# A change to a kernel

A Trainium2 kernel in Tile. Each change is traced through the code before it is run; then its result is given, and at the end why.

## The reference

~~~python
import numpy as np
import jax
import jax.numpy as jnp
def _softmax(x, axis=-1):
    return jax.nn.softmax(x, axis=axis)
def _gelu(x):
    return jax.nn.gelu(x, approximate=True)
def _silu(x):
    return jax.nn.silu(x)
def _sigmoid(x):
    return jax.nn.sigmoid(x)
def _layernorm(x, axis=-1, eps=1e-05):
    m = jnp.mean(x, axis=axis, keepdims=True)
    v = jnp.var(x, axis=axis, keepdims=True)
    return (x - m) / jnp.sqrt(v + eps)
def _scatter_add(tgt, idx, src, axis=0):
    return tgt.at[idx].add(src)
def _segment_sum(src, seg, n):
    return jax.ops.segment_sum(src, seg, n)
kernel_name = 'mk_seq_postln_d1_jaxref_r8_abd0ee'
def setup_inputs(seed: int=0):
    np.random.seed(seed)
    _w = jnp.asarray
    def _L0_attn_setup():
        import jax, jax.numpy as jnp
        import numpy as np
        MAX_WAVELENGTH = 10000.0
        NEG_INF = -1000000000.0
        def apply_rope(x):
            S, D = (x.shape[1], x.shape[-1])
            inv_freq = 1.0 / MAX_WAVELENGTH ** (jnp.arange(0, D, 2, dtype=jnp.float32) / D)
            t = jnp.arange(S, dtype=jnp.float32)[:, None] * inv_freq[None, :]
            emb = jnp.concatenate([t, t], axis=-1)
            cos = jnp.cos(emb)[None, :, None, :].astype(x.dtype)
            sin = jnp.sin(emb)[None, :, None, :].astype(x.dtype)
            x1, x2 = jnp.split(x, 2, axis=-1)
            rotated = jnp.concatenate([-x2, x1], axis=-1)
            return x * cos + rotated * sin
        key = jax.random.key(seed)
        k1, k2, k3 = jax.random.split(key, 3)
        B, S, dim = (2, 256, 128)
        x = jax.random.normal(k1, (B, S, dim), dtype=jnp.float32)
        w_qkv = jax.random.normal(k2, (dim, 3 * dim), dtype=jnp.float32) * dim ** (-0.5)
        w_proj = jax.random.normal(k3, (dim, dim), dtype=jnp.float32) * dim ** (-0.5)
        b_proj = jnp.zeros((dim,), dtype=jnp.float32)
        return {'x': x, 'w_qkv': w_qkv, 'w_proj': w_proj, 'b_proj': b_proj}
    _L0_attn_in = _L0_attn_setup()
    def _L0_ffn_setup():
        import jax, jax.numpy as jnp
        import numpy as np
        N_EMBD = 128
        NUM_EXPERTS = 8
        TOP_K = 2
        D_FF = 4 * N_EMBD
        B, S = (4, 256)
        key = jax.random.key(seed)
        ks = jax.random.split(key, 7)
        scale = lambda fan_in: 1.0 / np.sqrt(fan_in)
        x = jax.random.normal(ks[0], (B, S, N_EMBD), dtype=jnp.float32)
        W_router = jax.random.normal(ks[1], (N_EMBD, NUM_EXPERTS), dtype=jnp.float32) * scale(N_EMBD)
        b_router = jnp.zeros((NUM_EXPERTS,), dtype=jnp.float32)
        W1 = jax.random.normal(ks[2], (NUM_EXPERTS, N_EMBD, D_FF), dtype=jnp.float32) * scale(N_EMBD)
        b1 = jnp.zeros((NUM_EXPERTS, D_FF), dtype=jnp.float32)
        W2 = jax.random.normal(ks[3], (NUM_EXPERTS, D_FF, N_EMBD), dtype=jnp.float32) * scale(D_FF)
        b2 = jnpp = jnp.zeros((NUM_EXPERTS, N_EMBD), dtype=jnp.float32)
        return {'x': x, 'W_router': W_router, 'b_router': b_router, 'W1': W1, 'b1': b1, 'W2': W2, 'b2': b2}
    _L0_ffn_in = _L0_ffn_setup()
    _d = {'L0_attn_x': _L0_attn_in['x'], 'L0_attn_w_qkv': _L0_attn_in['w_qkv'], 'L0_attn_w_proj': _L0_attn_in['w_proj'], 'L0_attn_b_proj': _L0_attn_in['b_proj'], 'L0_ffn_W_router': _L0_ffn_in['W_router'], 'L0_ffn_b_router': _L0_ffn_in['b_router'], 'L0_ffn_W1': _L0_ffn_in['W1'], 'L0_ffn_b1': _L0_ffn_in['b1'], 'L0_ffn_W2': _L0_ffn_in['W2'], 'L0_ffn_b2': _L0_ffn_in['b2']}
    _x0 = _d['L0_attn_x']
    _d['L0_attn_x'] = jax.random.normal(jax.random.fold_in(jax.random.key(seed), 1), (16, 256, 128), dtype=_x0.dtype)
    del _x0
    return _d
def reference(L0_attn_x, L0_attn_w_qkv, L0_attn_w_proj, L0_attn_b_proj, L0_ffn_W_router, L0_ffn_b_router, L0_ffn_W1, L0_ffn_b1, L0_ffn_W2, L0_ffn_b2):
    def _L0_attn_ref(x, w_qkv, w_proj, b_proj):
        import jax, jax.numpy as jnp
        import numpy as np
        MAX_WAVELENGTH = 10000.0
        NEG_INF = -1000000000.0
        def apply_rope(x):
            S, D = (x.shape[1], x.shape[-1])
            inv_freq = 1.0 / MAX_WAVELENGTH ** (jnp.arange(0, D, 2, dtype=jnp.float32) / D)
            t = jnp.arange(S, dtype=jnp.float32)[:, None] * inv_freq[None, :]
            emb = jnp.concatenate([t, t], axis=-1)
            cos = jnp.cos(emb)[None, :, None, :].astype(x.dtype)
            sin = jnp.sin(emb)[None, :, None, :].astype(x.dtype)
            x1, x2 = jnp.split(x, 2, axis=-1)
            rotated = jnp.concatenate([-x2, x1], axis=-1)
            return x * cos + rotated * sin
        B, S, dim = x.shape
        heads = 16
        head_dim = dim // heads
        scale = head_dim ** (-0.5)
        qkv = x @ w_qkv
        qkv = qkv.reshape(B, S, 3, heads, head_dim)
        Q, K, V = (qkv[:, :, 0], qkv[:, :, 1], qkv[:, :, 2])
        Q = apply_rope(Q)
        K = apply_rope(K)
        attn = jnp.einsum('bqhd,bkhd->bhqk', Q, K) * scale
        causal = jnp.tril(jnp.ones((S, S), dtype=bool))[None, None]
        attn = jnp.where(causal, attn, jnp.asarray(NEG_INF, attn.dtype))
        attn = jax.nn.softmax(attn, axis=-1)
        out = jnp.einsum('bhqk,bkhd->bqhd', attn, V).reshape(B, S, dim)
        return out @ w_proj + b_proj
    def _L0_ffn_ref(x, W_router, b_router, W1, b1, W2, b2):
        import jax, jax.numpy as jnp
        import numpy as np
        N_EMBD = 128
        NUM_EXPERTS = 8
        TOP_K = 2
        D_FF = 4 * N_EMBD
        B, S = (4, 256)
        Bv, Sv, D = x.shape
        flat_x = x.reshape(-1, D)
        T = flat_x.shape[0]
        logits = flat_x @ W_router + b_router
        top_vals, top_idx = jax.lax.top_k(logits, TOP_K)
        neg_inf = jnp.full_like(logits, -jnp.inf)
        sparse_logits = neg_inf.at[jnp.arange(T)[:, None], top_idx].set(top_vals)
        router_weights = jax.nn.softmax(sparse_logits, axis=-1)
        final_output = jnp.zeros_like(flat_x)
        for e in range(NUM_EXPERTS):
            expert_mask = jnp.any(top_idx == e, axis=-1)
            h = jax.nn.relu(flat_x @ W1[e] + b1[e])
            y = h @ W2[e] + b2[e]
            w = router_weights[:, e] * expert_mask.astype(x.dtype)
            final_output = final_output + y * w[:, None]
        return final_output.reshape(Bv, Sv, D)
    x = L0_attn_x
    x = _layernorm(x + _L0_attn_ref(x, L0_attn_w_qkv, L0_attn_w_proj, L0_attn_b_proj), axis=-1)
    x = _layernorm(x + _L0_ffn_ref(x, L0_ffn_W_router, L0_ffn_b_router, L0_ffn_W1, L0_ffn_b1, L0_ffn_W2, L0_ffn_b2), axis=-1)
    return x
~~~

## The kernel

This version passes the check below. Parts that the changes do not touch are left out, as marked.

~~~python
from contextlib import ExitStack
import numpy as np
import concourse.bass as bass
import concourse.tile as tile
from concourse import mybir
from concourse.bass import ts
from concourse.masks import make_identity
from concourse._compat import with_exitstack
F32 = mybir.dt.float32
I32 = mybir.dt.int32
AF = mybir.ActivationFunctionType
ALU = mybir.AluOpType
AX = mybir.AxisListType
PSUM = bass.MemoryType.PSUM
DRAM = bass.MemoryType.DRAM
PE, SP = mybir.EngineType.PE, mybir.EngineType.SP
ACT, DVE = mybir.EngineType.Activation, mybir.EngineType.DVE
P = 128
HEADS = 16
HD = 8
GROUPS = 4
EPS = 1e-5
MASKED = -1e30
LEAST, MOST = 2.0**-40, 2.0**40
# ... lines 25 to 41 left out
):
    nc = tc.nc
    V = nc.vector
    B, S, D = x.shape
    E, _, FF = w1.shape
    NT, FC = S // P, FF // P
    const = ctx.enter_context(tc.tile_pool(name="g_const", bufs=1))
    p1 = ctx.enter_context(tc.tile_pool(name="g_p1", bufs=1))
    p2 = ctx.enter_context(tc.tile_pool(name="g_p2", bufs=2))
    ps_a = ctx.enter_context(tc.tile_pool(name="g_ps_a", bufs=2, space=PSUM))
    ps_b = ctx.enter_context(tc.tile_pool(name="g_ps_b", bufs=2, space=PSUM))
    ps_c = ctx.enter_context(tc.tile_pool(name="g_ps_c", bufs=1, space=PSUM))
    wqkv_sb = const.tile([P, 3, D], F32, name="g_wqkv")
    rope_sb = const.tile([P, 2, 2, S], F32, name="g_rope")
    rows_sb = const.tile([P, GROUPS], F32, name="g_rows")
    wproj_sb = const.tile([P, D], F32, name="g_wproj")
    bproj_sb = const.tile([P, D], F32, name="g_bproj")
    wr_sb = const.tile([P, E], F32, name="g_wr")
    br_sb = const.tile([P, E], F32, name="g_br")
    b1_sb = const.tile([P, E, FC], F32, name="g_b1")
    w1_sb = const.tile([P, E, FF], F32, name="g_w1")
    w2_sb = const.tile([P, E, FC, D], F32, name="g_w2")
    b2_sb = const.tile([P, E, D], F32, name="g_b2")
    def row(v, n):
        return v.rearrange("(o d) -> o d", o=1).to_broadcast([P, n])
# ... lines 67 to 79 left out
    ident = const.tile([P, P], F32, name="g_ident")
    make_identity(nc, ident)
    causal = const.tile([P, P], F32, name="g_causal")
# ... lines 83 to 92 left out
    rank = const.tile([P, NT, E], F32, name="g_rank")
    for e in range(E):
        nc.gpsimd.memset(rank[:, :, e : e + 1], float(E - e))
    neg_half = const.tile([P, NT], F32, name="g_neg_half")
    nc.gpsimd.memset(neg_half, -0.5)
    wsw_sb = const.tile([P, 2, D], F32, name="g_wsw")
# ... lines 99 to 103 left out
    def normalize(dst, r):
        mv = p1.tile([P, NT, 2], F32, tag="mv", name="g_mv")
        for t in range(NT):
            st = p1.tile([P, 6], F32, tag="st", name="g_st")
            V.bn_stats(st, r[:, t, :])
            V.bn_aggr(mv[:, t, :], st)
        rstd = p1.tile([P, NT], F32, tag="rstd", name="g_rstd")
# ... lines 111 to 121 left out
    with tc.For_i(0, B, 1) as b:
        xt = p1.tile([P, NT, D], F32, tag="x", name="g_x")
        nc.sync.dma_start(xt, x[bass.ds(b, 1)].rearrange("o (t p) d -> p (o t) d", p=P))
        ps = ps_a.tile([P, S], F32, tag="a", name="g_xT")
        for t in range(NT):
            nc.tensor.transpose(ps[:, ts(t, P)], xt[:, t, :], ident)
        xT = p1.tile([P, S], F32, tag="xT", name="g_xT")
        nc.scalar.copy(xT, ps)
        turned = []
        for s in range(2):
            ps = ps_a.tile([P, 2, S], F32, tag="a", name="g_qk")
            nc.tensor.matmul(ps[:, 0, :], wqkv_sb[:, s, :], xT, start=True, stop=True)
            nc.tensor.matmul(ps[:, 1, :], wsw_sb[:, s, :], xT, start=True, stop=True)
            parts = p1.tile([P, 2, S], F32, tag="parts", name="g_parts")
            V.tensor_tensor(parts, ps, rope_sb[:, s, :, :], ALU.mult)
            qk = p1.tile([P, S], F32, tag=f"qk{s}", name="g_qk")
            V.tensor_tensor(qk, parts[:, 0, :], parts[:, 1, :], ALU.add)
            turned.append(qk)
        qT, kT = turned
        kTm = p1.tile([P, 4, S], F32, tag="kTm", name="g_kTm")
        for j in range(4):
            V.tensor_scalar(kTm[:, j, :], kT, rows_sb[:, j : j + 1], None, ALU.mult)
        va = p1.tile([P, NT, HEADS, HD + 1], F32, tag="va", name="g_va")
        nc.gpsimd.memset(va[:, :, :, HD : HD + 1], 1.0)
        ps = ps_a.tile([P, NT, D], F32, tag="a", name="g_v")
# ... lines 147 to 154 left out
        x1 = p1.tile([P, NT, D], F32, tag="x1", name="g_x1")
        r = p1.tile([P, NT, D], F32, tag="r", name="g_r")
        for q in range(NT):
            nk = (q + 1) * P
            av = ps_c.tile([P, HEADS, 16], F32, tag="av", name="g_av")
            for h in range(HEADS):
                g, j = h // 4, h % 4
                rg = slice(32 * g, 32 * g + 32)
                ps = ps_b.tile([P, nk], F32, tag="sc", name="g_sc")
# ... lines 164 to 168 left out
                nmax = p2.tile([P, 1], F32, tag="nmax", name="g_nmax")
                V.tensor_reduce(nmax, ps, AX.X, ALU.max, negate=True)
                pr = p2.tile([P, nk], F32, tag="pr", name="g_pr")
                nc.scalar.activation(pr, ps, AF.Exp, bias=nmax)
                pst = ps_b.tile([P, q + 1, P], F32, tag="tr", name="g_tr")
                for kt in range(q + 1):
                    nc.tensor.transpose(pst[:, kt, :], pr[:, ts(kt, P)], ident)
                pT = p2.tile([P, q + 1, P], F32, tag="pT", name="g_pT")
# ... lines 177 to 185 left out
            rec = p1.tile([P, HEADS, 1], F32, tag="rec", name="g_rec")
            V.reciprocal(rec, av[:, :, HD : HD + 1])
            o = p1.tile([P, HEADS, HD], F32, tag="o", name="g_o")
# ... lines 189 to 191 left out
            ps = ps_a.tile([P, P], F32, tag="a", name="g_oT")
            nc.tensor.transpose(ps, o.rearrange("p h d -> p (h d)"), ident)
            oT = p1.tile([P, P], F32, tag="oT", name="g_oT")
            nc.scalar.copy(oT, ps)
            ps = ps_a.tile([P, D], F32, tag="a", name="g_proj")
# ... lines 197 to 200 left out
        ps = ps_a.tile([P, S], F32, tag="a", name="g_x1T")
        for t in range(NT):
            nc.tensor.transpose(ps[:, ts(t, P)], x1[:, t, :], ident)
        x1T = p1.tile([P, S], F32, tag="x1T", name="g_x1T")
        nc.scalar.copy(x1T, ps)
        ps = ps_a.tile([P, NT, E], F32, tag="a", name="g_lg")
        for t in range(NT):
            nc.tensor.matmul(ps[:, t, :], x1T[:, ts(t, P)], wr_sb, start=True, stop=True)
        def small(name, last=E):
            return p1.tile([P, NT, last], F32, tag=name, name=f"g_{name}")
        def wide(t):
            return t.to_broadcast([P, NT, E])
# ... lines 213 to 215 left out
        def first_max(v, tag):
            m, key, k = small(f"m{tag}", 1), small(f"key{tag}"), small(f"k{tag}", 1)
            hot = small(f"hot{tag}")
            V.tensor_reduce(m, v, AX.X, ALU.max)
            V.tensor_tensor(key, v, wide(m), ALU.is_equal)
            V.tensor_tensor(key, key, rank, ALU.mult)
            V.tensor_reduce(k, key, AX.X, ALU.max)
            V.tensor_tensor(hot, key, wide(k), ALU.is_equal)
            return m, hot
# ... lines 225 to 231 left out
        nc.scalar.activation(ex, ex, AF.Exp)
        V.tensor_tensor(ex, ex, hot1, ALU.mult)
        total = small("total", 1)
        V.tensor_reduce(total, ex, AX.X, ALU.add)
        V.reciprocal(total, total)
        wt = small("wt")
        V.tensor_tensor(wt, ex, wide(total), ALU.mult)
        acc = p1.tile([P, NT, D], F32, tag="acc", name="g_acc")
        V.tensor_copy(acc, x1)
        for e in range(E):
            hT = p2.tile([P, FC, S], F32, tag="hT", name="g_hT")
            for c in range(FC):
                ps = ps_a.tile([P, S], F32, tag="a", name="g_h")
                nc.tensor.matmul(ps, w1_sb[:, e, ts(c, P)], x1T, start=True, stop=True)
                nc.scalar.activation(hT[:, c, :], ps, AF.Relu, bias=b1_sb[:, e, c : c + 1])
            for t in range(NT):
                ps = ps_a.tile([P, D], F32, tag="a", name="g_y")
                for c in range(FC):
                    nc.tensor.matmul(
                        ps,
                        hT[:, c, ts(t, P)],
                        w2_sb[:, e, c, :],
                        start=(c == 0),
                        stop=(c == FC - 1),
                    )
                y = p2.tile([P, D], F32, tag="y", name="g_y")
                V.tensor_tensor(y, ps, b2_sb[:, e, :], ALU.add)
                V.scalar_tensor_tensor(
                    acc[:, t, :], y, wt[:, t, e : e + 1], acc[:, t, :], ALU.mult, ALU.add
                )
        fin = p1.tile([P, NT, D], F32, tag="fin", name="g_fin")
        normalize(fin, acc)
        nc.sync.dma_start(out[bass.ds(b, 1)].rearrange("o (t p) d -> p (o t) d", p=P), fin)
CHUNKS = [[4, 4, 2], [6]]
WARM = 12
SPARE = 2
RANK = {
    "scatter": 55.0,
    "early": 45.0,
    "block": 150.0,
    "step": 1.0,
    "send": 200.0,
    "back": -500.0,
    "late": 2.0,
}
class Held:
    def __init__(self, pool, tag, shape, dtype, bufs):
        self.pool, self.tag, self.shape, self.dtype, self.bufs = pool, tag, shape, dtype, bufs
        self.t, self.taken, self.left, self.free = None, False, 0, 0.0
        self.writers, self.readers = [], []
    def get(self):
        if self.t is None:
            self.t = self.pool.tile(self.shape, self.dtype, tag=self.tag, name=self.tag)
        return self.t
class Plan:
    SLACK, HOP, GAP = 0.1, 0.12, 0.3
    SETUP, RATE, LANDING = 1.2, 260.0, 0.7
    def __init__(self):
        self.ops, self.rings, self.banks = [], {}, set()
    def tile(self, pool, shape, tag, bufs, dtype=F32):
        return Held(pool, tag, shape, dtype, bufs)
    def op(
        self, engine, cost, rank, fn, reads=(), writes=(), after=(), kb=0.0, part=None, port=None
    ):
        o = {"engine": engine, "cost": cost, "rank": rank, "fn": fn, "kb": kb, "part": part}
        o["port"] = engine == "POOL" if port is None else port
        o["held"], o["writes"] = list(dict.fromkeys([*reads, *writes])), list(writes)
        before = list(after)
        for h in reads:
            before += h.writers
        for h in writes:
            before += [w for w in h.writers if part is None or w["part"] != part] + h.readers
        for h in reads:
            h.readers.append(o)
        for h in writes:
            h.writers.append(o)
        for h in o["held"]:
            h.left += 1
        o["waits"] = before = list({id(b): b for b in before}.values())
        o["n"], o["then"], o["at"] = len(before), [], 0.0
        for b in before:
            b["then"].append(o)
        o["i"] = len(self.ops)
        self.ops.append(o)
        return o
    def order(self):
        free, out = {}, []
        ready = [o for o in self.ops if not o["n"]]
        def wanted(o):
            tiles = [h for h in o["held"] if not h.taken]
            for h in o["writes"]:
                if not h.taken and h.tag in self.banks:
                    for r in h.readers:
                        tiles += [n for n in r["writes"] if not n.taken]
            return list(dict.fromkeys(tiles))
# ... lines 327 to 341 left out
        while ready:
# ... lines 343 to 357 left out
            for h in wanted(o):
                h.taken = True
                self.rings[h.tag].append(h)
            for h in o["held"]:
                h.left -= 1
                h.free = max(h.free, o["end"] + self.HOP)
            for n in o["then"]:
# ... lines 365 to 367 left out
                if not n["n"]:
                    ready.append(n)
            o["start"] = s
            out.append(o)
        assert len(out) == len(self.ops)
        return out
    def emit(self):
        for o in self.order():
            o["fn"]()
# ... lines 377 to 394 left out
):
    nc = tc.nc
    V = nc.vector
    B, S, D = x.shape
    E, _, FF = w1.shape
    NT = S // P
    FC = FF // P
    HW = HEADS // 2
    ROUTED = CHUNKS
    TC = max(max(g) for g in ROUTED) * NT
    x_t = x.rearrange("b (t p) d -> p (b t) d", p=P)
    out_t = out.rearrange("b (t p) d -> p (b t) d", p=P)
    const = ctx.enter_context(tc.tile_pool(name="const", bufs=1))
    p1 = ctx.enter_context(tc.tile_pool(name="p1", bufs=1))
    p2 = ctx.enter_context(tc.tile_pool(name="p2", bufs=2))
    p3 = ctx.enter_context(tc.tile_pool(name="p3", bufs=3))
    p4 = ctx.enter_context(tc.tile_pool(name="p4", bufs=4))
    p6 = ctx.enter_context(tc.tile_pool(name="p6", bufs=6))
    p8 = ctx.enter_context(tc.tile_pool(name="p8", bufs=8))
    dram = ctx.enter_context(tc.tile_pool(name="dram", bufs=1, space=DRAM))
    ps_sc = ctx.enter_context(tc.tile_pool(name="ps_sc", bufs=1, space=PSUM))
    ps_o = ctx.enter_context(tc.tile_pool(name="ps_o", bufs=1, space=PSUM))
    ps_m = ctx.enter_context(tc.tile_pool(name="ps_m", bufs=3, space=PSUM))
    DR, DX = D + E, D + 2
    NOWHERE = 1 << 30
    recs = dram.tile([B, HW, NT * S], F32, name="recs")
    wqk_sb = const.tile([P, 2, D], F32, name="wqk_sb")
    wvr_sb = const.tile([P, DR], F32, name="wvr_sb")
    rope_sb = const.tile([P, 2, 2, S], F32, name="rope_sb")
    rows_sb = const.tile([P, GROUPS], F32, name="rows_sb")
    wproj_sb = const.tile([P, 2, DR], F32, name="wproj_sb")
    br_sb = const.tile([P, 1, E], F32, name="br_sb")
    b1_sb = const.tile([P, E, FC], F32, name="b1_sb")
    b2_sb = const.tile([P, E, D], F32, name="b2_sb")
    w2_sb = const.tile([P, E, FC, D], F32, name="w2_sb")
    mv_sb = const.tile([P, B * NT, 2], F32, name="mv_sb")
    rstd_sb = const.tile([P, B * NT, 1], F32, name="rstd_sb")
    x1_sb = const.tile([P, B * NT, DR], F32, name="x1_sb")
    dens = const.tile([P, B, HW * NT * S // P], F32, name="dens")
# ... lines 434 to 436 left out
    def op(*a, **kw):
        return plans[-1].op(*a, **kw)
    def tile_of(pool, tag, shape, dtype=F32):
        return plans[-1].tile(pool, shape, tag, bufs[pool], dtype)
    def mats(rank, cost, fn, **kw):
        return op("PE", cost, rank, fn, **kw)
    def dma(rank, kb, fn, **kw):
        return op("SP", 0.48, rank, fn, kb=kb, **kw)
    load = nc.sync.dma_start
    marks = [[] for _ in range(B)]
    xs = [tile_of(p6, "x", [P, NT, DR]) for _ in range(B)]
    def load_x(b):
        dma(
            10.0 * b - 60.0 if b else -100.0,
            128,
            lambda: load(xs[b].get()[:, :, 0:D], x_t[:, b * NT : (b + 1) * NT, :]),
            writes=[xs[b]],
        )
    load_x(0)
    qk_op = dma(
        -99.0, 128, lambda: load(wqk_sb, w_qkv[:, 0 : 2 * D].rearrange("d (s e) -> d s e", s=2))
    )
    rope_op = [
        dma(
            -98.0,
            256,
            lambda s=s: load(
                rope_sb[:, :, s, :],
                rope.rearrange("p (a c s) -> p a c s", a=2, c=2)[:, s],
# ... lines 466 to 468 left out
    ]
    rows_op = dma(-97.0, 2, lambda: load(rows_sb, rows))
    vr_ops = [
        dma(-96.0, 64, lambda: load(wvr_sb[:, 0:D], w_qkv[:, 2 * D : 3 * D])),
        dma(-96.0, 4, lambda: load(wvr_sb[:, D:DR], w_router)),
    ]
    ident = const.tile([P, P], F32, name="ident")
    ones = const.tile([P, P], F32, name="ones")
    vaug = [
        const.tile([P, NT, HW, 2, 32], F32, tag=f"va{i}", name=f"va{i}") for i in range(2)
    ]
    before = const.tile([P, P], F32, name="before")
    rank = const.tile([P, TC, E], F32, name="rank")
    NB_MAX = max(max(2 * E - 2 + E - 1, sum(g) * NT + 1 - E) for g in ROUTED)
    first = const.tile([1, NB_MAX, E], F32, name="first")
    less_of = const.tile([1, NB_MAX, E], F32, name="less")
    which_of = const.tile([1, NB_MAX, 1], F32, name="which")
    used, sum_ = const.tile([1, E], F32, name="used"), const.tile([1, E], F32, name="sum")
    twos, step = const.tile([1, E + 1], F32, name="twos"), const.tile([1, E], F32, name="step")
    fill = const.tile([1, E], I32, name="fill")
    over = const.tile([1, len(ROUTED)], F32, name="over")
    any_over = const.tile([1, 1], I32, name="any_over")
    blank = const.tile([P, DX], F32, name="blank")
    begin = [const.tile([P, E], F32, tag=f"begin{r}", name="begin") for r in range(len(ROUTED))]
    eps = const.tile([P, 1], F32, name="eps")
    neg_half = const.tile([P, NT, 1], F32, name="neg_half")
# ... lines 495 to 500 left out
    for va in vaug:
        def clear_va(va=va):
            nc.gpsimd.memset(va, 0.0)
            nc.gpsimd.memset(va[:, :, :, :, HD : HD + 1], 1.0)
        va_ops.append(op("POOL", 1.2, -97.0, clear_va))
    def tables():
        nc.gpsimd.affine_select(
# ... lines 508 to 523 left out
        )
        nc.gpsimd.memset(blank, 0.0)
        nc.gpsimd.memset(blank[:, D : D + 1].bitcast(I32), NOWHERE)
        for chunks, start in zip(ROUTED, begin):
            for e in range(E):
                nc.gpsimd.memset(start[:, e : e + 1], float(e * (sum(chunks) * NT + 1) * P))
    table_op = op("POOL", 5.0, 12.0, tables, after=[ones_op])
    wsw_sb = const.tile([P, 2, D], F32, name="wsw_sb")
    swap_ops = []
    for s in range(2):
        def swap_halves(s=s):
            src = wqk_sb[:, s, :].rearrange("p (h t i) -> p h t i", t=2, i=HD // 2)
            dst = wsw_sb[:, s, :].rearrange("p (h t i) -> p h t i", t=2, i=HD // 2)
            for t in range(2):
                V.tensor_copy(dst[:, :, t, :], src[:, :, 1 - t, :])
        swap_ops.append(op("DVE", 0.6, -90.0 + s, swap_halves, after=[qk_op]))
    proj_ops = []
    for g in range(GROUPS):
        for u in range(2):
            def load_proj(g=g, u=u):
                at = 32 * g + 16 * u
                load(
                    wproj_sb[at : at + HD, :, 0:D],
                    w_proj[32 * g : 32 * g + 32, :].rearrange(
                        "(t u d) e -> u d t e", t=2, u=2
                    )[u],
                )
            proj_ops.append(dma(-60.0, 8, load_proj, after=[clear_proj]))
    proj_ops.append(
        dma(
            -59.0,
            1,
            lambda: load(wproj_sb[HD : HD + 1, 0, 0:D], b_proj.rearrange("(o d) -> o d", o=1)),
            after=[clear_proj],
        )
# ... lines 559 to 561 left out
    cs_sb = const.tile([P, 1, E], F32, name="cs_sb")
    def turn_w():
        for t in range(2):
            nc.tensor.transpose(ps_w.get()[:, t, :], wproj_sb[:, t, 0:D], ident)
    def fold():
        for t in range(2):
            nc.tensor.matmul(
                ps_wr.get()[:, t, :],
                turned_w.get()[:, t, :],
                wvr_sb[:, D:DR],
                start=True,
                stop=True,
            )
        nc.tensor.matmul(ps_wr.get()[:, 2, :], ones, wvr_sb[:, D:DR], start=True, stop=True)
    def fold_out():
        V.tensor_copy(wproj_sb[:, :, D:DR], ps_wr.get()[:, 0:2, :])
        V.tensor_copy(cs_sb, ps_wr.get()[:, 2:3, :])
# ... lines 579 to 589 left out
    for b in range(1, B):
        load_x(b)
    br_op = dma(
        0.0,
        4,
        lambda: load(
            br_sb.rearrange("p o e -> p (o e)"),
            b_router.rearrange("(o e) -> o e", o=1).to_broadcast([P, E]),
        ),
    )
    def load_biases():
        with nc.allow_non_contiguous_dma(reason="a bias per partition, once"):
            load(b1_sb, b1.rearrange("e (c p) -> p e c", p=P))
    def load_w2(e):
        load(w2_sb[:, e, :, :], w2[e].rearrange("(c p) d -> p c d", p=P))
    def late_loads():
        into = b2.rearrange("(o e) d -> o e d", o=1).to_broadcast([P, E, D])
        return [
            dma(20.0, 64, load_biases, after=marks[0]),
            dma(20.0, 512, lambda: load(b2_sb, into), after=marks[1]),
            *[
                dma(20.0 + 5.0 * e, 256, lambda e=e: load_w2(e), after=marks[2 + e // 2])
                for e in range(E)
            ],
        ]
    def moments_of(mv, r):
        st = p4.tile([P, 6], F32, tag="st", name="st")
        V.bn_stats(st, r)
        V.bn_aggr(mv, st)
    def guess(v, y):
        nc.scalar.activation(y, v, AF.Ln, bias=eps)
        nc.scalar.activation(y, y, AF.Exp, scale=-0.5)
    def refine(v, y, n):
        a = p4.tile([P, n * NT, 1], F32, tag="newton", name="newton")
        V.scalar_tensor_tensor(a, v, EPS, y, ALU.add, ALU.mult)
        V.scalar_tensor_tensor(a, a, -0.5, y, ALU.mult, ALU.mult)
        V.scalar_tensor_tensor(y, a, 1.5, y, ALU.add, ALU.mult)
# ... lines 627 to 632 left out
    def attention(b):
# ... lines 634 to 636 left out
        def turn():
            for t in range(NT):
                nc.tensor.transpose(ps_x.get()[:, ts(t, P)], xt.get()[:, t, 0:D], ident)
# ... lines 640 to 645 left out
            def project(s=s, ps=ps):
                for c, w in enumerate((wqk_sb, wsw_sb)):
                    nc.tensor.matmul(
                        ps.get()[:, c, :], w[:, s, :], xT.get(), start=True, stop=True
                    )
            mats(z, 0.96, project, reads=[xT], writes=[ps], after=[swap_ops[s]])
            def turn_parts(s=s, ps=ps, part=part):
                V.tensor_tensor(part.get(), ps.get()[:, 0], rope_sb[:, 0, s, :], ALU.mult)
                V.tensor_tensor(ps.get()[:, 1], ps.get()[:, 1], rope_sb[:, 1, s, :], ALU.mult)
# ... lines 655 to 682 left out
        def project_v():
            for t in range(NT):
                nc.tensor.matmul(
                    ps_v.get()[:, t, :],
                    xT.get()[:, ts(t, P)],
                    wvr_sb,
                    start=True,
                    stop=True,
                )
        def place_v():
            nc.scalar.copy(
                va_t.rearrange("p t w u c -> p t (w u) c")[:, :, :, 0:HD],
                ps_v.get()[:, :, 0:D].rearrange("p t (h d) -> p t h d", d=HD),
            )
            nc.scalar.copy(xt.get()[:, :, D:DR], ps_v.get()[:, :, D:DR])
# ... lines 698 to 700 left out
        for r in range(3):
# ... lines 702 to 705 left out
            pr = tile_of(p2, f"pr{r}", [P, GROUPS, nj, nq])
            probs.append(pr)
            def score(ps=ps, kt=kt, js=js):
                for g in range(GROUPS):
                    rg = slice(32 * g, 32 * g + 32)
                    nc.tensor.matmul(
                        ps.get()[:, g],
                        qk.get()[rg, 1, ts(kt, P)],
                        qTm.get()[rg, js, kt * P : S],
                        start=True,
                        stop=True,
                    )
            def mask(pr=pr, nj=nj):
                nc.gpsimd.affine_select(
                    out=pr.get()[:, :, :, 0:P],
                    in_=pr.get()[:, :, :, 0:P],
                    compare_op=ALU.is_ge,
                    fill=0.0,
                    base=0,
                    pattern=[[0, GROUPS], [0, nj], [1, P]],
                    channel_multiplier=-1,
                )
            marks[b].append(mats(z + RANK["late"], 1.07, score, reads=[qk, qTm], writes=[ps]))
            op(
                "ACT",
# ... lines 731 to 760 left out
        spread = tile_of(p2, "spread", [P, NT, S])
        go = dma(
            z + RANK["late"],
            16,
            lambda: load(den, o.get()[HD : P : 2 * HD].rearrange("r t s -> r (t s)")),
            reads=[o],
        )
        dens_ops.append(go)
        op("DVE", 0.27, z + RANK["late"], lambda: V.reciprocal(rec.get(), den), writes=[rec], after=[go])
        go = dma(z + RANK["late"], 16, lambda: load(recs[b], rec.get()), reads=[rec])
        dma(
            z + RANK["late"],
            256,
            lambda: load(
                spread.get().rearrange("p t s -> p (t s)"),
                recs[b]
# ... lines 777 to 792 left out
        def project_o():
            for q in range(NT):
                for t in range(2):
                    nc.tensor.matmul(
                        ps_p.get()[:, q, :],
                        o.get()[:, t, ts(q, P)],
                        wproj_sb[:, t, :],
                        start=(t == 0),
                        stop=(t == 1),
                    )
        mats(z + RANK["late"], 1.04, project_o, reads=[o], writes=[ps_p], after=[fold_op, *proj_ops])
        tt = slice(b * NT, (b + 1) * NT)
        def residual():
            V.tensor_tensor(x1_sb[:, tt, :], ps_p.get(), xt.get(), ALU.add)
        def stats():
            for t in range(b * NT, (b + 1) * NT):
                moments_of(mv_sb[:, t, :], x1_sb[:, t, 0:D])
        held = op("DVE", 0.45, z + RANK["late"], residual, reads=[ps_p, xt])
        seen.append(op("DVE", 0.83, z + RANK["late"], stats, after=[held]))
        if b in last_of:
            n = last_of[b]
            normalize(b + 1 - n, n, z + RANK["late"], seen[-n:])
    def normalize(b, n, z, before):
        tt = slice(b * NT, (b + n) * NT)
        v, y = mv_sb[:, tt, 1:2], rstd_sb[:, tt, :]
        def scale(b):
            for t in range(b * NT, (b + 1) * NT):
                V.tensor_scalar(
                    x1_sb[:, t, 0:D],
                    x1_sb[:, t, 0:D],
                    mv_sb[:, t, 0:1],
                    rstd_sb[:, t, :],
                    ALU.subtract,
                    ALU.mult,
                )
        go = op("ACT", 0.44, z, lambda: guess(v, y), after=before)
        go = op("DVE", 0.5, z, lambda: refine(v, y, n), after=[go], port=True)
        for i in range(n):
            x1_ops.append(op("DVE", 0.53, z, lambda i=i: scale(b + i), after=[go], port=True))
    class Routed:
        def __init__(self, r, b0, n):
            self.r, self.b0, self.n, self.t0, self.T = r, b0, n, b0 * NT, n * NT
            self.ND = max(0, self.T + 1 - E)
            self.NB = 2 * self.T + E - 1 - 2 * self.ND
            self.room = (self.T + 1) * P
            self.rows = dram.tile([E * self.room + P, DX], F32, tag=f"rows{r}", name="rows")
            self.back = dram.tile([2 * self.T * P, D], F32, tag=f"back{r}", name="back")
            self.dest = const.tile([P, 2, self.T], I32, tag=f"dest{r}", name="dest")
            self.late_wt = const.tile([P, self.T, 1], F32, tag=f"lwt{r}", name="late_wt")
            self.ends = const.tile([1, E], I32, tag=f"ends{r}", name="ends")
            self.expert, self.row = [], []
            for k, n in enumerate((self.NB, self.ND)):
                self.expert.append(const.tile([1, n], I32, tag=f"expert{r}{k}", name="expert"))
                self.row.append(const.tile([1, n], I32, tag=f"row{r}{k}", name="row"))
            self.put, self.counts, self.second = [], None, []
            self.put.append(
                dma(
                    10.0 * b0 + 20.0,
                    64,
                    lambda: self.fill(E * self.room),
                    after=[table_op, *marks[b0]],
                )
            )
        def fill(self, row):
            into = self.rows[row : row + P, :] if isinstance(row, int) else row
            self.own(load(into, blank))
        def own(self, put):
            tc.declare_no_dep(put.ins, group=f"put{self.r}", reason="rows of their own")
            tc.add_to_no_dep_group(f"put{self.r}", put.ins)
    def route(g, b, n):
        T, t0 = n * NT, b * NT
        z = 10.0 * (b + n)
        keep = {}
        tt = slice(t0, t0 + T)
        gt = slice(t0 - g.t0, t0 - g.t0 + T)
        def small(name, last=E):
            keep[name] = t = p2.tile([P, T, last], F32, tag=name, name=name)
            return t
        def wide(t):
            return t.to_broadcast([P, T, E])
        def first_max(v, tag):
            m, key, k = small(f"m{tag}", 1), small(f"key{tag}"), small(f"k{tag}", 1)
            hot = small(f"hot{tag}")
            V.tensor_reduce(m, v, AX.X, ALU.max)
            V.tensor_tensor(key, v, wide(m), ALU.is_equal)
            V.tensor_tensor(key, key, rank[:, :T, :], ALU.mult)
            V.tensor_reduce(k, key, AX.X, ALU.max)
            V.tensor_tensor(hot, key, wide(k), ALU.is_equal)
            return m, hot
        def logits():
            lg, off = small("lg"), small("off")
            V.tensor_tensor(off, wide(mv_sb[:, tt, 0:1]), wide(cs_sb), ALU.mult)
            V.tensor_tensor(lg, x1_sb[:, tt, D:DR], off, ALU.subtract)
            V.tensor_tensor(lg, lg, wide(rstd_sb[:, tt, :]), ALU.mult)
            V.tensor_tensor(lg, lg, wide(br_sb), ALU.add)
        def choose():
            first_max(keep["lg"], "1")
        def choose_next():
            rest = small("rest")
            V.scalar_tensor_tensor(rest, keep["hot1"], -3e38, keep["lg"], ALU.mult, ALU.add)
            first_max(rest, "2")
            V.tensor_tensor(small("hot"), keep["hot1"], keep["hot2"], ALU.add)
            V.tensor_tensor(small("d", 1), keep["m2"], keep["m1"], ALU.subtract)
        psc = tile_of(ps_m, "m", [P, 2, T, E])
        def count():
            nc.tensor.matmul(psc.get()[:, 0], before, keep["hot"], start=True, stop=True)
            nc.tensor.matmul(psc.get()[:, 1], ones, keep["hot"], start=True, stop=True)
        def totals():
            last = begin[g.r] if g.counts is None else g.counts
            st = p2.tile([P, T + 1, E], F32, tag="starts", name="starts")
            V.tensor_copy(st[:, 0, :], last)
            for t in range(T):
                V.tensor_tensor(st[:, t + 1, :], st[:, t, :], psc.get()[:, 1, t, :], ALU.add)
            g.counts = st[:, T, :]
            V.tensor_tensor(small("place"), psc.get()[:, 0], st[:, 0:T, :], ALU.add)
        def places():
            for k, h in enumerate((keep["hot1"], keep["hot2"])):
                V.tensor_tensor(h, h, keep["place"], ALU.mult)
                with nc.allow_low_precision(reason="whole numbers"):
                    V.tensor_reduce(
                        g.dest[:, k, gt].rearrange("p (t o) -> p t o", o=1), h, AX.X, ALU.add
                    )
        def weights_exp():
            nc.scalar.activation(keep["d"], keep["d"], AF.Exp)
        def weights():
            s, w0 = small("s", 1), small("w0", 1)
            V.tensor_scalar(s, keep["d"], 1.0, None, ALU.add)
            V.reciprocal(w0, s)
            V.tensor_copy(x1_sb[:, tt, D + 1 : DX], w0)
            V.tensor_tensor(g.late_wt[:, gt, :], keep["d"], w0, ALU.mult)
        def aims(k):
            nc.gpsimd.iota(
                x1_sb[:, tt, D : D + 1].bitcast(I32),
                pattern=[[2 * NT * P, n], [2, NT]],
                base=2 * (t0 - g.t0) * P + k,
                channel_multiplier=2 * NT,
            )
            if k:
                nc.gpsimd.tensor_copy(x1_sb[:, tt, D + 1 : DX], g.late_wt[:, gt, :])
        def scatter(t, k):
# ... lines 933 to 943 left out
            )
        counted = [g.placed] if b > g.b0 else []
        if b + n < g.b0 + g.n:
            z += RANK["early"]
        chosen = op("DVE", 1.05, z, logits, after=[*x1_ops[b : b + n], br_op, table_op])
        chosen = op("DVE", 1.15, z, choose, after=[chosen])
        chosen = op("DVE", 1.9, z, choose_next, after=[chosen])
# ... lines 951 to 957 left out
        for k in range(2):
            if k:
                aimed = op("POOL", 0.7, z, lambda: aims(1), after=first_put)
            for t in range(t0, t0 + T):
                first_put.append(
                    op(
                        "POOL",
# ... lines 965 to 970 left out
                )
        g.put += first_put
    found = []
    def finish(g):
        z = 10.0 * (g.b0 + g.n)
        one = ones[0:1, 0:1].to_broadcast([1, E])
        def table():
            ends, start = g.counts[0:1, :], begin[g.r][0:1, :]
            V.tensor_copy(g.ends, ends)
            V.tensor_tensor(used, ends, start, ALU.subtract)
        def pairs():
            V.tensor_copy(fill, used)
            V.tensor_scalar(fill, fill, -2 * P, None, ALU.bitwise_and)
            V.tensor_copy(step, fill)
            V.tensor_tensor_scan(sum_, one, step, 0.0, ALU.mult, ALU.add)
            V.tensor_scalar(sum_, sum_, float(2 * P * g.ND), None, ALU.min)
            V.tensor_copy(twos[:, 0:1], sum_[:, 0:1])
            V.tensor_tensor(twos[:, 1:E], sum_[:, 1:E], sum_[:, 0 : E - 1], ALU.subtract)
            V.tensor_scalar(step, twos[:, 0:E], -1.0, float(g.room), ALU.mult, ALU.add)
            V.tensor_scalar(sum_, sum_, 0.5, None, ALU.mult)
        def singles():
# ... lines 992 to 1000 left out
            V.tensor_scalar(
                over[:, g.r : g.r + 1],
                sum_[:, E - 1 : E],
                float(P * (g.NB - SPARE)),
                None,
                ALU.is_gt,
# ... lines 1007 to 1009 left out
            def wide(v):
                return v.rearrange("p (o e) -> p o e", o=1).to_broadcast([1, n, E])
            def experts():
                V.tensor_tensor(less, first[:, :n, :], wide(sum_), ALU.is_ge)
                V.tensor_reduce(which, less, AX.X, ALU.add)
                V.tensor_scalar(
                    g.expert[k].rearrange("p (n o) -> p n o", o=1),
                    which,
                    float(E - 1),
                    None,
                    ALU.min,
                )
# ... lines 1022 to 1037 left out
        def pad(e):
            row = nc.values_load(
                g.ends[0:1, e : e + 1],
                engines=[SP],
                min_val=0,
                max_val=E * g.room - P,
                skip_runtime_bounds_check_because="an expert has a block more than its rows",
            )
            g.fill(g.rows[bass.ds(row, P), :])
        go = op("DVE", 0.3, z, table, after=[g.placed, *found[-1:]])
        g.put += [op("SP", 0.8, z, lambda e=e: pad(e), kb=64, after=[go]) for e in range(E)]
        g.ready, g.known = [None, None], [None, None]
        for k, n, fn, cost in ((1, g.ND, pairs, 1.65), (0, g.NB, singles, 1.6)):
# ... lines 1051 to 1053 left out
            go = g.known[k] = op("DVE", 1.1 + 0.02 * n, z, starts, after=[go])
        found.append(go)
    def number(table, j, most, engine):
        return nc.values_load(
            table[0:1, j : j + 1],
            engines=[engine],
            min_val=0,
            max_val=most,
            skip_runtime_bounds_check_because="never negative, and a minimum was taken",
        )
    def block(g, j, k):
# ... lines 1065 to 1078 left out
        def load_w():
            e = number(expert, j, E - 1, SP)
            load(w.get(), w1[bass.ds(e, 1), :, :].rearrange("o p f -> (o p) f"))
        def load_rows():
            row = number(row_of, j, E * g.room - k * P, SP)
            load(
                rows_in.get()[:, 0:n, :],
                g.rows[bass.ds(row, n * P), :].rearrange("(n p) d -> p n d", p=P),
            )
        def turn():
            for i in range(n):
                into = ps_t.get()[:, 0, i * P : (i + 1) * P]
                nc.tensor.transpose(into, rows_in.get()[:, i, 0:D], ident)
        op("SP", 0.85, z, load_w, kb=256, writes=[w], after=[g.ready[k]])
        op("SP", 0.75, z, load_rows, kb=64 * n, writes=[rows_in], after=[*g.put, g.known[k]])
        mats(z, 0.12 * n + 0.01, turn, reads=[rows_in], writes=[ps_t])
        op(
# ... lines 1096 to 1102 left out
        def first_layer(i):
            for c in range(per):
                nc.tensor.matmul(
                    ps_h[i].get()[:, c, :],
                    w.get()[:, ts(i * per + c, P)],
                    rT.get()[:, 0 : n * P],
                    start=True,
                    stop=True,
                )
        def bend(i):
            e = number(expert, j, E - 1, ACT)
            for c in range(per):
                at = i * per + c
                bias = b1_sb[:, bass.ds(e, 1), at : at + 1].rearrange("p o c -> p (o c)")
                nc.scalar.activation(
                    hT.get()[:, at, 0 : n * P], ps_h[i].get()[:, c, :], AF.Relu, bias=bias
                )
        def second_layer():
            e = number(expert, j, E - 1, PE)
            for i in range(n):
                for c in range(FC):
                    nc.tensor.matmul(
                        ps_y.get()[:, i, :],
                        hT.get()[:, c, i * P : (i + 1) * P],
                        w2_sb[:, bass.ds(e, 1), c, :].rearrange("p o d -> p (o d)"),
                        start=(c == 0),
                        stop=(c == FC - 1),
                    )
        def add_bias():
            e = number(expert, j, E - 1, DVE)
            V.tensor_tensor(
                y.get()[:, 0:n, :],
                ps_y.get()[:, 0:n, :],
                b2_sb[:, bass.ds(e, 1), :].to_broadcast([P, n, D]),
                ALU.add,
            )
        def weigh():
            for i in range(n):
                nc.scalar.activation(
                    yw.get()[:, i, :],
                    y.get()[:, i, :],
                    AF.Copy,
                    scale=rows_in.get()[:, i, D + 1 : DX],
                )
        def send(i):
            put = nc.gpsimd.indirect_dma_start(
                out=g.back[:, :],
                out_offset=bass.IndirectOffsetOnAxis(
                    ap=rows_in.get()[:, i, D : D + 1].bitcast(I32), axis=0
# ... lines 1152 to 1156 left out
            )
            tc.declare_no_dep(put.ins, group=f"back{g.r}", reason="rows of their own")
            tc.add_to_no_dep_group(f"back{g.r}", put.ins)
        for i in range(n):
            mats(z, 0.87 if k else 0.9, lambda i=i: first_layer(i), reads=[rT, w], writes=[ps_h[i]])
        for i in range(n):
# ... lines 1163 to 1171 left out
            )
        g.second.append(mats(z, 0.9 * n, second_layer, reads=[hT], writes=[ps_y], after=ready))
        op("DVE", 0.09 + 0.13 * n, z, add_bias, reads=[ps_y], writes=[y], after=ready)
        op("ACT", 0.32 * n, z, weigh, reads=[y, rows_in], writes=[yw])
# ... lines 1176 to 1179 left out
    def combine(g, sent):
        z0 = 2000.0 + RANK["back"] + 1000.0 * g.r
        last = g.r == len(ROUTED) - 1
        def rows_of(b):
            return slice(g.t0 + b * NT, g.t0 + (b + 1) * NT)
        acc, room = [], tile_of(ps_sc, "sc", [P, GROUPS, 2, S])
        for b in range(g.n):
            if not last:
                acc.append(tile_of(p2, "acc", [P, NT, D]))
            elif b < GROUPS:
                acc.append(tile_of(ps_sc, f"acc{b}", []))
                acc[b].get = lambda b=b: room.get()[:, b].rearrange(
                    "p a (o d) -> p (a o) d", d=D
                )[:, 0:NT, :]
            else:
                acc.append(tile_of(ps_m, "m", [P, NT, D]))
            def begin(b=b):
                rows = x1_sb[:, rows_of(b), 0:D]
                nc.tensor.matmul(
                    acc[b].get(), ident, rows, start=True, stop=False, skip_group_check=True
                )
# ... lines 1201 to 1203 left out
        for b in range(g.n):
# ... lines 1205 to 1208 left out
            def fetch(b=b, ys=ys):
                back = g.back.rearrange("(b p j) d -> b p (j d)", p=P, j=2 * NT)
                load(ys.get().rearrange("p t k d -> p (t k d)"), back[b])
            def add(b=b, ys=ys):
                a = acc[b].get()
# ... lines 1214 to 1226 left out
            def stats(b=b, mv=mv):
                for n in range(NT):
                    moments_of(mv.get()[:, n, :], acc[b].get()[:, n, :])
            def power(mv=mv, rstd=rstd):
                nc.gpsimd.tensor_scalar(rstd.get(), mv.get()[:, :, 1:2], EPS, None, ALU.add)
                nc.gpsimd.tensor_tensor(rstd.get(), rstd.get(), neg_half, ALU.pow)
            def shift(mv=mv, rstd=rstd, off=off):
                V.scalar_tensor_tensor(
                    off.get(), mv.get()[:, :, 0:1], -1.0, rstd.get(), ALU.mult, ALU.mult
                )
            def scale(b=b, rstd=rstd, off=off, yout=yout):
                for n in range(NT):
                    nc.scalar.activation(
                        yout.get()[:, n, :],
                        acc[b].get()[:, n, :],
                        AF.Identity,
                        bias=off.get()[:, n, :],
                        scale=rstd.get()[:, n, :],
                    )
# ... lines 1246 to 1273 left out
            op("ACT", 0.76, z, scale, reads=[acc[b], rstd, off], writes=[yout])
            dma(
                z,
                128,
                lambda b=b, yout=yout: load(out_t[:, rows_of(b), :], yout.get()),
                reads=[yout],
            )
    def keep_warm():
        g = groups[-1]
        idle = tile_of(ps_o, "ps_o", [P, NT, S])
        def turn_over():
            nc.tensor.matmul(
                idle.get()[:, 0, :], ident, rope_sb[:, 0, 0, :], start=True, stop=True
            )
        for i in range(WARM):
            mats(2900.0, 0.43, turn_over, writes=[idle], after=g.second)
    def check():
        z, flat = 10.0 * B + 100.0, dens.rearrange("p b f -> p (b f)")
        good, count = tile_of(p2, "spread", [P, NT, S]), const.tile([P, 1], F32, name="count")
        psg = tile_of(ps_m, "m", [1, 1])
        def within():
            t = good.get().rearrange("p t s -> p (t s)")
            V.tensor_scalar(t, flat, LEAST, None, ALU.is_ge)
            V.scalar_tensor_tensor(t, flat, MOST, t, ALU.is_le, ALU.mult)
            V.tensor_reduce(count, t, AX.X, ALU.add)
        def total():
            nc.tensor.matmul(psg.get(), count, ones[:, 0:1], start=True, stop=True)
        def missing():
            V.tensor_scalar(spoiled, psg.get(), -1.0, float(B * HEADS * S), ALU.mult, ALU.add)
        def exceeded():
            with nc.allow_low_precision(reason="0 or 1"):
                V.tensor_reduce(any_over, over, AX.X, ALU.max)
# ... lines 1306 to 1309 left out
    def leftover():
        some = nc.values_load(any_over[0:1, 0:1])
        with tc.If(some > 0):
            plans.append(Plan())
            for g in groups:
                sent = []
                for j in range(g.NB - SPARE, g.NB):
                    sent += block(g, j, 0)
                combine(g, sent)
            for o in plans[-1].ops:
                o["fn"]()
    for b in range(B):
        attention(b)
    late = late_loads()
    b0, groups = 0, []
    for r, chunks in enumerate(ROUTED):
        g = Routed(r, b0, sum(chunks))
        for n in chunks:
            route(g, b0, n)
            b0 += n
        finish(g)
        sent = []
        for k, blocks in ((1, g.ND), (0, g.NB - SPARE)):
            for j in range(blocks):
                sent += block(g, j, k)
        combine(g, sent)
        groups.append(g)
    check()
    keep_warm()
# ... lines 1339 to 1343 left out
def kernel_body(ctx: ExitStack, tc: tile.TileContext, *args: bass.AP):
    pool = ctx.enter_context(tc.tile_pool(name="flag", bufs=1))
    spoiled = pool.tile([1, 1], I32, name="spoiled")
    main_path(tc, spoiled, *args)
    bad = tc.nc.values_load(spoiled[0:1, 0:1])
    with tc.If(bad > 0):
        general_path(tc, *args)
_INS = [
# ... lines 1352 to 1362 left out
_OUTS = [((16, 256, 128), "float32")]
def _rope(S):
    inv = (1.0 / np.float32(10000.0) ** (np.arange(0, HD, 2, dtype=np.float32) / HD)).astype(np.float32)
    t = np.arange(S, dtype=np.float32)[None, :] * np.concatenate([inv, inv])[:, None]
    sign = np.where(np.arange(HD) < HD // 2, -1.0, 1.0)[:, None]
    cos, sin = np.cos(t.astype(np.float64)), sign * np.sin(t.astype(np.float64))
    scale = HD**-0.5
    one = np.concatenate([cos * scale, sin * scale, cos, sin], axis=1)
    return np.tile(one, (HEADS, 1)).astype(np.float32)
def _rows():
    return (np.arange(P)[:, None] % 32 // HD == np.arange(4)[None, :]).astype(np.float32)
def kernel(**inputs):
# ... lines 1375 to 1381 left out
    for name, a in given.items():
        arrays[f"in_{name}_dram"] = a
        args.append(
            nc.dram_tensor(
# ... lines 1386 to 1388 left out
    for i, (shape, dtype) in enumerate(_OUTS):
        dt = mybir.dt.from_np(np.dtype(dtype))
        args.append(nc.dram_tensor(f"out_{i}_dram", shape, dt, kind="ExternalOutput").ap())
# ... lines 1392 to 1397 left out
~~~

## The check

Each version is built for the chip and then run in the instruction-level simulator with its race detector on. The run must end, and the outputs must be finite and agree with the reference within bounds. A version can fail by a data race, a semaphore race, a deadlock, NaN or inf, wrong values, a read of memory that it has not written, or a refusal by the build. The simulator fills memory that was never written with NaN and refuses most reads of bytes that still belong to an earlier tile. Tile gives a tile its slot at its first write; tiles of one tag take their slots in the order in which the code first writes them, while other ready work may be reordered; a deadlock over slots is found when the kernel is built.

## Change 1, to the kernel above

~~~diff
--- before.py
+++ after.py
@@ -264,7 +264,7 @@
         nc.sync.dma_start(out[bass.ds(b, 1)].rearrange("o (t p) d -> p (o t) d", p=P), fin)
 CHUNKS = [[4, 4, 2], [6]]
 WARM = 12
-SPARE = 2
+SPARE = 6
 RANK = {
     "scatter": 55.0,
     "early": 45.0,
~~~

### Trace

1. The diff has one hunk: `SPARE = 2` becomes `SPARE = 6`. Printed uses are the threshold `float(P * (g.NB - SPARE))` written to `over`, the main loop `range(j)` over `g.NB - SPARE` single blocks, and the `leftover()` loop `range(g.NB - SPARE, g.NB)`. No tile shape, pool or tag depends on it; `NB_MAX` does not use it.

2. Group sizes. `CHUNKS = [[4, 4, 2], [6]]` with NT=2 gives T=20 and T=12. For group 0, ND = 20+1-8 = 13 and NB = 40+7-26 = 21. For group 1, ND = 5 and NB = 24+7-10 = 21. Main-path single blocks fall from 19 to 15 in each group, and leftover blocks rise from 2 to 6 in each group. Both agree with `NB_MAX` = max(14+7, 13) = 21, so the tables `first`, `expert` and `row` keep their size and no index passes 20.

3. Does the build meet a new slot problem? In main, blocks j = 0, 7 and 14 use the same code as before, and 15 to 18 disappear. In `leftover()`, ops are emitted in creation order, block after block, j=15..20, with the same tags as the former j=19, 20. Each `block` creates its tiles and consumes them before the next begins. The parts of `block` left out cannot be checked, but the printed lines carry no block count in a shape. `WARM` and `g.second` stay populated. Nothing there deadlocks by the count alone.

4. How many single blocks does the data need? Group 0 has 20*128 = 2560 tokens, two choices each: 5120 rows. `pairs` rounds each expert's use down to a multiple of 256 and caps the cumulative sum at `2 * P * g.ND` = 3328. Eight experts near 640 rows give about 2 pairs each, 16 in total, capped at 13. Remaining rows: 5120-3328 = 1792, exactly 14 full blocks, before each expert's partial block is rounded up. Eight partial blocks waste about half a block each, so about 18 single blocks. The maximum is 21, which matches NB.

5. Group 1: 3072 rows, about 384 per expert, about 8 pairs capped at 5 (1280 rows). Again 1792 remain, 14 full blocks plus about 4 of rounding: about 18. If the experts filled fewer pairs than the cap, even more singles would follow.

6. The old threshold of 19 covers about 18. The new one is 15, met only when total rounding waste is one block or less across eight experts. Random router counts make that very unlikely, in both groups. So `over` becomes 1, and blocks 15, 16, 17 hold real rows that the main path does not process.

7. Does `leftover()` close it? It runs j=15..20 and repeats `combine`, which reads `x1_sb` and `g.back` afresh, so the intent is to rewrite `out`. As a final value this could be right: the first `combine` does not write `x1_sb` in its printed lines, and Tile orders the second `out` store after the first.

8. What does the first `combine` read, though? `for k, blocks in (...)` issues pairs and 15 singles, then `combine(g, sent)` runs unconditionally, before any `tc.If(some > 0)`. Its `fetch` does `load(ys.get()..., back[b])` over every row of the batch. `g.back` is `dram.tile([2 * self.T * P, D])`; printed writers are only the indirect `send` DMAs. `blank` is loaded into `g.rows`, never into `g.back`.

9. Each token choice owns one row of `back`: `aims` gives 2*T*P distinct numbers. Rows of blocks 15 to 17, some hundreds per group, have no writer before this fetch. That DRAM was never written, so the fetch meets NaN in `back`. If it were tolerated there, `add` would join it to `acc`; then `stats` and `scale` would carry NaN to `yout`, and a NaN store would go to `out`. A later rewrite does not undo NaN met on the way. Part of `add` is left out; weighting already happens in `weigh`, so no printed line masks the missing rows.

10. Ordering: `send` DMAs in a no-dependency group target distinct rows, and the second fetch follows them through Tile. No new race is seen from printed lines.

11. Weighing: the build is expected to succeed. The first fault met is the main-path `fetch` of `back` rows whose blocks were moved behind the `If`; it depends on data, but about 18 blocks against 15 makes it near certain. The cause is an unwritten read and it should surface as NaN. If NaN on the way were tolerated, the leftover path could still restore the outputs, which leaves some chance of a pass.

Verdict before the run: it produces NaN or inf (chance of passing: 20 in 100).

### Result

The version produced NaN or inf.

~~~text
NonfiniteError: back_133 has 8832 nan elements, 13.4765625%
~~~

## Trying a fix

Step 9 found this: `back_133` is a `g.back` tile, and 8832 of 65536 elements are 69 of the 512 rows in one `fetch`. A repair must define every row before `send`; zeroing `back` keeps `SPARE = 6` and lets `leftover()` supply the moved blocks.

~~~diff
--- before.py
+++ after.py
@@ -854,4 +854,15 @@
                 )
             )
+            self.put.append(
+                dma(
+                    10.0 * b0 + 20.0,
+                    128 * self.T,
+                    self.clear_back,
+                    after=[table_op, *marks[b0]],
+                )
+            )
+        def clear_back(self):
+            for i in range(2 * self.T):
+                load(self.back[i * P : (i + 1) * P, :], blank[:, 0:D])
         def fill(self, row):
             into = self.rows[row : row + P, :] if isinstance(row, int) else row
~~~

Columns 0 to 127 of `blank` are zero, and `2 * self.T` loads cover `back`. Since `load_rows` follows `g.put`, the clears are emitted before any `send`; they stay outside its no-dependency group, so Tile orders them. The first `combine` is then finite but incomplete, and the second rewrites `out`. The main risk is the leftover path, now likely exercised with real rows; more DMA waits are a smaller risk. Chance of passing: 66 in 100.

The patched version passed the check.

The pass confirms finite outputs and that `leftover()` restores the values; the patched version was not run on a chip. The patch quiets the check: the zeros feed a first `out` that the second `combine` replaces. In the plan's order it places `load_rows` after the clears. The call of `leftover()` and parts of `add` and `send` are in left-out lines, so the try rests on them too. "A repair must define every row before `send`" is too strong: the unsent rows need values before `fetch`, and delaying `combine` past the leftover blocks should serve too (not run).

## Why change 1 failed

The rule that decides the case is the simulator's, stated with the check: memory never written is filled with NaN, and here the check stopped at it in `back`. The lines were protected before the change by `g.NB - SPARE` = 21 - 2 = 19 main-path blocks, which covered the demand in the passing kernel, so the first `fetch` found every row sent.

`leftover()` sends the remaining rows, and its `combine` stores `out` again. For the last group the printed `begin` restarts `acc` with `start=True` from `x1_sb`; the other group's `acc` is not in PSUM, and the lines that start it are left out. On a chip, stale bytes would likely spoil only the first, overwritten `out`, so only the checker objects (not run).

The trace in hindsight. The forecast was right. Steps 4, 6, 8 and 9 decided it and hold. The last sentence of step 5 supposes a case that cannot arise: rounding down loses less than one pair per expert, so 5120 rows always give at least 13 pairs and 3072 rows at least 5, and the cap is always reached. The result settles the doubt whether real data passes 15 blocks. The check stopped with NaN in `back`, so the spread to `out` in step 9 was not run, and it leans on the partly left-out `add`. Step 1 misquotes the main loop, which is `for j in range(blocks)`; nothing later turns on it. Step 3 rests on left-out parts of `block`. Step 7's view that the second `combine` restores the values is supported by the patched version's pass.

To carry over. When a change moves work from a main path into a conditional fallback, check whether the main path still reads the full result buffer before the fallback runs, and count real demand against the reduced number of blocks.
